# Four-layer adapter chain with LoRA, gathered weights and sign-mask product

A Trainium2 kernel in raw Bass, and a series of changes to it. Each change is traced through the code, then its result is given.

Step `t` runs layer `l` on batch item `t - l`, so up to four items are in flight; the first and last steps are unrolled and the middle ones run in a hardware loop with `t` in a register. SP loads the inputs and the weights chosen by the ids, PE transposes and multiplies into PSUM, ACT rounds operands to a high part, DVE and GPSIMD form the low remainders, and GPSIMD stores the output. Each `products` call is the sum of high-high, high-low and low-high matmuls. One semaphore per kind of per-item event counts upward with `t`, and each engine waits for the count that belongs to its item. `base_w` and `w3` get an identity added, are transposed and are split once, at the start and in step 1.

## The inputs

The reference program's inputs, by name, type and shape:

~~~text
x: float32 [8, 128, 512]
itok_B_6_15: int32 [8]
itok_B_3_7: int32 [8]
itok_B_1_14: int32 [8]
condB_coeff: float32 [8]
mask_Bx4096x4096_ik1: int32 [8, 512, 512]
L0_cond_base_weight: float32 [512, 512]
L0_cond_base_bias: float32 [512]
L0_cond_lora_A_w: float32 [32, 16, 512]
L0_cond_lora_B_w: float32 [32, 512, 16]
L1_cond_weight: float32 [8, 512, 512]
L2_cond_weight: float32 [16, 512, 512]
L3_cond_W: float32 [512, 512]
L3_cond_b: float32 [512]
~~~

## The kernel

This version passes the check below.

~~~python
from contextlib import ExitStack
import concourse.bass as bass
from concourse import mybir
ALU = mybir.AluOpType
ACT = mybir.ActivationFunctionType
F32 = mybir.dt.float32
F32R = mybir.dt.float32r
I32 = mybir.dt.int32
P = 128
Q = 32
def adapter_chain(nc, x, ids_lora, ids_w1, ids_w2, coeff, mask, base_w, base_b, lora_a, lora_b, w1, w2, w3, b3, out):
    NB, S, D = x.shape
    C = D // P
    R = lora_a.shape[1]
    KB = D // Q
    assert S == P and D == P * C and 2 * R == Q and R * C <= P
    ctx = ExitStack()
    with ctx:
        def sb(name, shape, dt=F32):
            return ctx.enter_context(nc.sbuf_tensor(name, shape, dt))
        def ps(name, shape):
            return ctx.enter_context(nc.psum_tensor(name, shape, F32))
        def sem(name):
            return ctx.enter_context(nc.semaphore(name))
        ident = sb("ident", [P, P])
        ids = sb("ids", [1, 3 * NB], I32)
        coeff_all = sb("coeff_all", [P, NB])
        bias_row = sb("bias_row", [1, 2 * D])
        bias_hi = sb("bias_hi", [1, 2 * D], F32R)
        bias_lo = sb("bias_lo", [1, 2 * D], F32R)
        ones2 = sb("ones2", [2, P], F32R)
        bias3 = sb("bias3", [2, D], F32R)
        base_raw = sb("base_raw", [P, C, D])
        w3_raw = sb("w3_raw", [P, C, D])
        base_hi = sb("base_hi", [P, C, D], F32R)
        base_lo = sb("base_lo", [P, C, D], F32R)
        w3_hi = sb("w3_hi", [P, C, D], F32R)
        w3_lo = sb("w3_lo", [P, C, D], F32R)
        w1_raw = sb("w1_raw", [P, KB, P])
        w2_raw = sb("w2_raw", [P, KB, P])
        w1_t = sb("w1_t", [P, C, D])
        w2_t = sb("w2_t", [P, C, D])
        w1_hi = sb("w1_hi", [P, C, D], F32R)
        w1_lo = sb("w1_lo", [P, C, D], F32R)
        w2_hi = sb("w2_hi", [P, C, D], F32R)
        w2_lo = sb("w2_lo", [P, C, D], F32R)
        mask_raw = sb("mask_raw", [P, C * D], I32)
        sign = sb("sign", [P, C, D], F32R)
        a_raw = sb("a_raw", [R, D])
        lora_at = sb("lora_at", [P, C, 3, 2 * R], F32R)
        b_raw = sb("b_raw", [3 * Q, KB, R])
        b_t = sb("b_t", [3 * Q, D])
        h_stack = sb("h_stack", [P, S], F32R)
        b_stack = sb("b_stack", [P, D], F32R)
        x_n = [sb(f"x{l}_n", [P, D]) for l in range(4)]
        x_hi = [sb(f"x{l}_hi", [P, C, S], F32R) for l in range(4)]
        x_lo = [sb(f"x{l}_lo", [P, C, S], F32R) for l in range(4)]
        diff = sb("diff", [P, D])
        y_n = sb("y_n", [P, D])
        ps_31 = ps("ps_31", [P, D])
        ps_sign = ps("ps_sign", [P, D])
        ps_20 = ps("ps_20", [P, D])
        ps_xt = [ps(f"ps_xt{k}", [P, C, S]) for k in range(2)]
        ps_lora = ps("ps_lora", [P, 512])
        ps_wt = [ps(f"ps_wt{k}", [P, C, P]) for k in range(2)]
        ps_h = ps_lora[0:3 * 2 * R, 0:S]
        ps_at = ps_lora[:, S:S + C * R].rearrange("p (c r) -> p c r", c=C)
        ids_ld = sem("ids_ld")
        small_ld = sem("small_ld")
        bias_put = sem("bias_put")
        base_ld = [sem(f"base_ld{k}") for k in range(C)]
        w3_ld = sem("w3_ld")
        x_ld = sem("x_ld")
        a_ld = sem("a_ld")
        b_ld = sem("b_ld")
        w1_ld = sem("w1_ld")
        w2_ld = sem("w2_ld")
        mask_ld = sem("mask_ld")
        y_st = sem("y_st")
        ident_zero = sem("ident_zero")
        ident_ok = sem("ident_ok")
        ones_ok = sem("ones_ok")
        bias_hi_ok = sem("bias_hi_ok")
        bias_lo_ok = sem("bias_lo_ok")
        diag_ok = sem("diag_ok")
        shared_tp = sem("shared_tp")
        shared_hi = sem("shared_hi")
        shared_lo = sem("shared_lo")
        x_tp = [sem(f"x{l}_tp") for l in range(4)]
        x_hi_ok = [sem(f"x{l}_hi_ok") for l in range(4)]
        x_lo_ok = [sem(f"x{l}_lo_ok") for l in range(4)]
        x_ok = [None] + [sem(f"x{l}_ok") for l in range(1, 4)]
        mm = [sem(f"mm{l}") for l in range(4)]
        a_tp = sem("a_tp")
        a_hi_ok = sem("a_hi_ok")
        a_lo_ok = sem("a_lo_ok")
        h_mm = sem("h_mm")
        h_hi_ok = sem("h_hi_ok")
        h_lo_ok = sem("h_lo_ok")
        b_tp = sem("b_tp")
        b_hi_ok = sem("b_hi_ok")
        b_lo_ok = sem("b_lo_ok")
        w1_tp = sem("w1_tp")
        w2_tp = sem("w2_tp")
        w1_hi_ok = sem("w1_hi_ok")
        w2_hi_ok = sem("w2_hi_ok")
        w1_lo_ok = sem("w1_lo_ok")
        w2_lo_ok = sem("w2_lo_ok")
        sign_ok = sem("sign_ok")
        diff_ok = sem("diff_ok")
        y_ok = sem("y_ok")
        LAST = NB + 3
        LOOP = (4, NB)
        def run_steps(eng, step):
            for t in range(LOOP[0]):
                step(t, [0 <= t - l < NB for l in range(4)])
            with eng.Fori(*LOOP) as t:
                step(t, [True] * 4)
            for t in range(LOOP[1], LAST):
                step(t, [0 <= t - l < NB for l in range(4)])
        def after(eng, s, n):
            if not isinstance(n, int) or n > 0:
                eng.wait_ge(s, n)
        halves = [(h * C // 2, (h + 1) * C // 2) for h in range(2)]
        block = ctx.enter_context(nc.Block())
        @block.sync
        def _(sp):
            def load_shared(dst, src, k, s):
                sp.dma_start(dst[:, k, :], src[k * P:(k + 1) * P, :]).then_inc(s, 16)
            sp.dma_start(x_n[0][:], x[0]).then_inc(x_ld, 16)
            for k in range(C):
                load_shared(base_raw, base_w, k, base_ld[k])
            for k, v in enumerate((ids_lora, ids_w1, ids_w2)):
                sp.dma_start(ids[:, k * NB:(k + 1) * NB], v.rearrange("(a b) -> a b", a=1)).then_inc(ids_ld, 16)
            for k, v in enumerate((base_b, b3)):
                sp.dma_start(bias_row[:, k * D:(k + 1) * D], v.rearrange("(a b) -> a b", a=1)).then_inc(small_ld, 16)
            sp.dma_start(coeff_all[:], coeff.rearrange("(a b) -> a b", a=1).broadcast_to([P, NB])).then_inc(small_ld, 16)
            sp.wait_ge(ids_ld, 3 * 16)
            def load_adapter(dst, weights, k, t, s):
                i = sp.value_load(ids[0:1, bass.ds(t + k * NB, 1)], min_val=0, max_val=weights.shape[0] - 1)
                for q in range(P // Q):
                    src = weights[bass.ds(i, 1), :, q * P:(q + 1) * P]
                    sp.dma_start(dst[q * Q:(q + 1) * Q], src.rearrange("a (k r) i -> (a r) k i", r=Q)).then_inc(s, 16)
            def step(t, on):
                if on[0]:
                    if not isinstance(t, int) or t > 0:
                        after(sp, x_tp[0], t)
                        sp.dma_start(x_n[0][:], x[bass.ds(t, 1)].rearrange("a s d -> (a s) d")).then_inc(x_ld, 16)
                    i = sp.value_load(ids[0:1, bass.ds(t, 1)], min_val=0, max_val=lora_a.shape[0] - 1)
                    after(sp, a_tp, t)
                    sp.dma_start(a_raw[:], lora_a[bass.ds(i, 1)].rearrange("a r d -> (a r) d")).then_inc(a_ld, 16)
                    after(sp, b_tp, t)
                    for q in range(3):
                        sp.dma_start(b_raw[q * Q:(q + 1) * Q],
                                     lora_b[bass.ds(i, 1)].rearrange("a (p k) r -> (a p) k r", k=KB)).then_inc(b_ld, 16)
                    after(sp, w1_tp, t * C)
                    load_adapter(w1_raw, w1, 1, t, w1_ld)
                    after(sp, w2_tp, t * C)
                    load_adapter(w2_raw, w2, 2, t, w2_ld)
                    if isinstance(t, int) and t == 0:
                        sp.wait_ge(bias_lo_ok, 1)
                        for dst, src in ((b_stack[3 * Q:3 * Q + 1], bias_hi[:, 0:D]), (b_stack[3 * Q + 1:3 * Q + 2], bias_lo[:, 0:D]),
                                         (bias3[0:1], bias_hi[:, D:2 * D]), (bias3[1:2], bias_lo[:, D:2 * D])):
                            sp.dma_start(dst.bitcast(F32), src.bitcast(F32)).then_inc(bias_put, 16)
                        for k in range(C):
                            load_shared(w3_raw, w3, k, w3_ld)
                if on[1]:
                    after(sp, sign_ok, t - 1)
                    sp.dma_start(mask_raw[:], mask[bass.ds(t - 1, 1)].rearrange("a (p c) o -> (a p) (c o)", c=C)).then_inc(mask_ld, 16)
            run_steps(sp, step)
        @block.gpsimd
        def _(pool):
            nc.gpsimd.memset(ident[:], 0.0).then_inc(ident_zero, 1)
            pool.wait_ge(ident_zero, 1)
            nc.gpsimd.affine_select(out=ident[:], in_=ident[:], compare_op=ALU.not_equal, fill=1.0, base=0,
                                    pattern=[[-1, P]], channel_multiplier=1).then_inc(ident_ok, 1)
            pool.wait_ge(ident_ok, 1)
            nc.gpsimd.memset(ones2[:].bitcast(F32), 1.0).then_inc(ones_ok, 1)
            pool.wait_ge(ones_ok, 1)
            nc.gpsimd.memset(h_stack[3 * Q:P].bitcast(F32), 1.0).then_inc(ones_ok, 1)
            pool.wait_ge(ones_ok, 2)
            def step(t, on):
                if on[3]:
                    pool.wait_ge(y_ok, t - 2)
                    pool.dma_start(out[bass.ds(t - 3, 1)].rearrange("a s d -> (a s) d"), y_n[:]).then_inc(y_st, 16)
                if on[0]:
                    for h, (a, b) in enumerate(halves):
                        pool.wait_ge(w1_hi_ok, 2 * t + h + 1)
                        nc.gpsimd.tensor_tensor(w1_lo[:, a:b], w1_t[:, a:b], w1_hi[:, a:b].bitcast(F32),
                                                ALU.subtract).then_inc(w1_lo_ok, 1)
            run_steps(pool, step)
            pool.wait_ge(y_st, 16 * NB)
        @block.scalar
        def _(act):
            act.wait_ge(small_ld, 3 * 16)
            nc.scalar.activation(bias_hi[:], bias_row[:], ACT.Copy).then_inc(bias_hi_ok, 1)
            def shared_round(dst, n):
                for k in range(C):
                    act.wait_ge(shared_tp, n + k + 1)
                    nc.scalar.activation(dst[:, :, k * P:(k + 1) * P], ps_wt[k % 2][:], ACT.Copy).then_inc(shared_hi, 1)
            def x_round(l, b):
                act.wait_ge(x_tp[l], b + 1)
                after(act, mm[l], b)
                nc.scalar.activation(x_hi[l][:], ps_xt[1 - l % 2][:], ACT.Copy).then_inc(x_hi_ok[l], 1)
            def w_round(dst, src, b, tp, used, ok):
                for h, (a, e) in enumerate(halves):
                    act.wait_ge(tp, C * b + e)
                    if h == 0:
                        after(act, used, b)
                    nc.scalar.activation(dst[:, a:e], src[:, a:e], ACT.Copy).then_inc(ok, 1)
            shared_round(base_hi, 0)
            def step(t, on):
                if on[1]:
                    x_round(1, t - 1)
                if on[3]:
                    act.wait_ge(mm[3], t - 2)
                    after(act, y_ok, t - 3)
                    nc.scalar.activation(diff[:], ps_sign[:], ACT.Copy,
                                         scale=coeff_all[:, bass.ds(t - 3, 1)]).then_inc(diff_ok, 1)
                if on[2]:
                    act.wait_ge(mask_ld, 16 * (t - 1))
                    after(act, mm[3], t - 2)
                    nc.scalar.activation(sign[:].rearrange("p c o -> p (c o)"), mask_raw[:], ACT.Copy,
                                         scale=2.0, bias=-1.0).then_inc(sign_ok, 1)
                if on[0]:
                    x_round(0, t)
                    act.wait_ge(a_tp, t + 1)
                    after(act, h_mm, t)
                    nc.scalar.activation(lora_at[:, :, :, 0:R], ps_at.unsqueeze(2).broadcast_to([P, C, 3, R]),
                                         ACT.Copy).then_inc(a_hi_ok, 1)
                if on[1]:
                    w_round(w2_hi, w2_t, t - 1, w2_tp, mm[2], w2_hi_ok)
                if on[2]:
                    x_round(3, t - 2)
                if on[0]:
                    act.wait_ge(b_tp, t + 1)
                    after(act, mm[0], t)
                    nc.scalar.activation(b_stack[0:3 * Q], b_t[:], ACT.Copy).then_inc(b_hi_ok, 1)
                    act.wait_ge(h_mm, t + 1)
                    nc.scalar.activation(h_stack[0:3 * Q], ps_h, ACT.Copy).then_inc(h_hi_ok, 1)
                    w_round(w1_hi, w1_t, t, w1_tp, mm[1], w1_hi_ok)
                    act.wait_ge(mm[0], t + 1)
                    after(act, x_ok[2], t)
                    nc.scalar.activation(x_n[1][:], ps_20[:], ACT.Copy).then_inc(x_ok[1], 1)
                if on[1]:
                    x_round(2, t - 1)
                if isinstance(t, int) and t == 1:
                    shared_round(w3_hi, C)
            run_steps(act, step)
        @block.vector
        def _(dve):
            def shared_diag(raw, k, n):
                v = raw[:, k, k * P:(k + 1) * P]
                nc.vector.tensor_tensor(v, v, ident[:], ALU.add).then_inc(diag_ok, 1)
            def shared_rest(lo, hi, n):
                for k in range(C):
                    dve.wait_ge(shared_hi, n + k + 1)
                    nc.vector.tensor_tensor(lo[:, :, k * P:(k + 1) * P], ps_wt[k % 2][:],
                                            hi[:, :, k * P:(k + 1) * P].bitcast(F32), ALU.subtract).then_inc(shared_lo, 1)
            def x_rest(l, b):
                dve.wait_ge(x_hi_ok[l], b + 1)
                nc.vector.tensor_tensor(x_lo[l][:], ps_xt[1 - l % 2][:], x_hi[l][:].bitcast(F32),
                                        ALU.subtract).then_inc(x_lo_ok[l], 1)
            def w_turn(dst, raw, b, ld, used, tp):
                dve.wait_ge(ld, 16 * (P // Q) * (b + 1))
                after(dve, used, 2 * b)
                for c in range(C):
                    nc.vector.transpose(dst[:, c, :].rearrange("p (k j) -> p k j", j=Q),
                                        raw[:].rearrange("p k (j c) -> p c k j", c=C)[:, c]).then_inc(tp, 1)
            dve.wait_ge(ident_ok, 1)
            for k in range(C):
                dve.wait_ge(base_ld[k], 16)
                shared_diag(base_raw, k, 0)
            dve.wait_ge(bias_hi_ok, 1)
            nc.vector.tensor_tensor(bias_lo[:], bias_row[:], bias_hi[:].bitcast(F32), ALU.subtract).then_inc(bias_lo_ok, 1)
            shared_rest(base_lo, base_hi, 0)
            def step(t, on):
                if on[1]:
                    w_turn(w2_t, w2_raw, t - 1, w2_ld, w2_lo_ok, w2_tp)
                    x_rest(1, t - 1)
                if on[0]:
                    dve.wait_ge(b_ld, 3 * 16 * (t + 1))
                    after(dve, b_lo_ok, t)
                    nc.vector.transpose(b_t[:].rearrange("q (p k) -> q k p", k=KB),
                                        b_raw[:].unsqueeze(2).broadcast_to([3 * Q, KB, 2, R])).then_inc(b_tp, 1)
                if on[3]:
                    dve.wait_ge(diff_ok, t - 2)
                    after(dve, y_st, 16 * (t - 3))
                    nc.vector.tensor_tensor(y_n[:], ps_31[:], diff[:], ALU.add).then_inc(y_ok, 1)
                if on[2]:
                    dve.wait_ge(mm[2], t - 1)
                    nc.vector.tensor_tensor(x_n[3][:], ps_20[:], x_n[2][:], ALU.add).then_inc(x_ok[3], 1)
                if on[0]:
                    x_rest(0, t)
                    dve.wait_ge(a_hi_ok, t + 1)
                    nc.vector.tensor_tensor(lora_at[:, :, :, R:2 * R], ps_at.unsqueeze(2).broadcast_to([P, C, 3, R]),
                                            lora_at[:, :, :, 0:R].bitcast(F32), ALU.subtract).then_inc(a_lo_ok, 1)
                    w_turn(w1_t, w1_raw, t, w1_ld, w1_lo_ok, w1_tp)
                if on[1]:
                    if on[2]:
                        dve.wait_ge(x_ok[3], t - 1)
                    dve.wait_ge(mm[1], t)
                    nc.vector.tensor_tensor(x_n[2][:], ps_31[:], x_n[1][:], ALU.add).then_inc(x_ok[2], 1)
                if on[2]:
                    x_rest(3, t - 2)
                if on[0]:
                    dve.wait_ge(b_hi_ok, t + 1)
                    nc.vector.tensor_tensor(b_stack[2 * Q:3 * Q], b_t[2 * Q:3 * Q], b_stack[2 * Q:3 * Q].bitcast(F32),
                                            ALU.subtract).then_inc(b_lo_ok, 1)
                    dve.wait_ge(h_hi_ok, t + 1)
                    nc.vector.tensor_tensor(h_stack[Q:2 * Q], ps_h[Q:2 * Q], h_stack[Q:2 * Q].bitcast(F32),
                                            ALU.subtract).then_inc(h_lo_ok, 1)
                if on[1]:
                    for h, (a, e) in enumerate(halves):
                        dve.wait_ge(w2_hi_ok, 2 * (t - 1) + h + 1)
                        nc.vector.tensor_tensor(w2_lo[:, a:e], w2_t[:, a:e], w2_hi[:, a:e].bitcast(F32),
                                                ALU.subtract).then_inc(w2_lo_ok, 1)
                    x_rest(2, t - 1)
                if isinstance(t, int) and t == 1:
                    dve.wait_ge(w3_ld, 16 * C)
                    for k in range(C):
                        shared_diag(w3_raw, k, C)
                    shared_rest(w3_lo, w3_hi, C)
            run_steps(dve, step)
        @block.tensor
        def _(pe):
            def shared_turn(raw, n):
                for k in range(C):
                    pe.wait_ge(diag_ok, n + k + 1)
                    after(pe, shared_lo, n + k - 1)
                    for c in range(C):
                        last = nc.tensor.transpose(ps_wt[k % 2][:, c, :], raw[:, k, c:D:C], ident[:])
                    last.then_inc(shared_tp, 1)
            def x_turn(l):
                for c in range(C):
                    last = nc.tensor.transpose(ps_xt[1 - l % 2][:, c, :], x_n[l][:, c:D:C], ident[:])
                last.then_inc(x_tp[l], 1)
            def products(dst, l, hi, lo, closes=True):
                for c in range(C):
                    nc.tensor.matmul(dst, x_hi[l][:, c], hi[:, c], start=(c == 0), stop=False)
                    nc.tensor.matmul(dst, x_hi[l][:, c], lo[:, c], start=False, stop=False)
                    last = nc.tensor.matmul(dst, x_lo[l][:, c], hi[:, c], start=False, stop=(closes and c == C - 1))
                return last
            pe.wait_ge(ident_ok, 1)
            shared_turn(base_raw, 0)
            def step(t, on):
                if on[3]:
                    pe.wait_ge(x_lo_ok[3], t - 2)
                    if isinstance(t, int) and t == 3:
                        pe.wait_ge(shared_lo, 2 * C)
                    products(ps_31[:], 3, w3_hi, w3_lo, closes=False)
                    nc.tensor.matmul(ps_31[:], ones2[:], bias3[:], start=False, stop=True)
                    pe.wait_ge(sign_ok, t - 2)
                    after(pe, diff_ok, t - 3)
                    for c in range(C):
                        nc.tensor.matmul(ps_sign[:], x_hi[3][:, c], sign[:, c], start=(c == 0), stop=False)
                        last = nc.tensor.matmul(ps_sign[:], x_lo[3][:, c], sign[:, c], start=False, stop=(c == C - 1))
                    last.then_inc(mm[3], 1)
                if on[1]:
                    pe.wait_ge(x_ok[1], t)
                    x_turn(1)
                if on[2]:
                    pe.wait_ge(x_lo_ok[2], t - 1)
                    pe.wait_ge(w2_lo_ok, 2 * (t - 1))
                    products(ps_20[:], 2, w2_hi, w2_lo).then_inc(mm[2], 1)
                if on[0]:
                    pe.wait_ge(a_ld, 16 * (t + 1))
                    pe.wait_ge(x_ld, 16 * (t + 1))
                    x_turn(0)
                    for c in range(C):
                        last = nc.tensor.transpose(ps_at[:, c, :], a_raw[:, c:D:C], ident[0:R, 0:R])
                    last.then_inc(a_tp, 1)
                if on[1]:
                    pe.wait_ge(x_lo_ok[1], t)
                    pe.wait_ge(w1_lo_ok, 2 * t)
                    if on[3]:
                        pe.wait_ge(y_ok, t - 2)
                    products(ps_31[:], 1, w1_hi, w1_lo).then_inc(mm[1], 1)
                if on[2]:
                    pe.wait_ge(x_ok[3], t - 1)
                    x_turn(3)
                if on[0]:
                    pe.wait_ge(x_lo_ok[0], t + 1)
                    pe.wait_ge(a_lo_ok, t + 1)
                    for c in range(C):
                        a = lora_at[:, c].rearrange("p n r -> p (n r)")
                        nc.tensor.matmul(ps_h, a, x_hi[0][:, c], start=(c == 0), stop=False)
                        last = nc.tensor.matmul(ps_h, a, x_lo[0][:, c], start=False, stop=(c == C - 1))
                    last.then_inc(h_mm, 1)
                    if isinstance(t, int) and t == 0:
                        pe.wait_ge(shared_lo, C)
                        pe.wait_ge(ones_ok, 2)
                        pe.wait_ge(bias_put, 4 * 16)
                    products(ps_20[:], 0, base_hi, base_lo, closes=False)
                    pe.wait_ge(h_lo_ok, t + 1)
                    pe.wait_ge(b_lo_ok, t + 1)
                    nc.tensor.matmul(ps_20[:], h_stack[0:3 * Q + 2], b_stack[0:3 * Q + 2],
                                     start=False, stop=True).then_inc(mm[0], 1)
                if on[1]:
                    pe.wait_ge(x_ok[2], t)
                    x_turn(2)
                if isinstance(t, int) and t == 1:
                    shared_turn(w3_raw, C)
            run_steps(pe, step)
_INS = ['x', 'itok_B_6_15', 'itok_B_3_7', 'itok_B_1_14', 'condB_coeff', 'mask_Bx4096x4096_ik1',
        'L0_cond_base_weight', 'L0_cond_base_bias', 'L0_cond_lora_A_w', 'L0_cond_lora_B_w',
        'L1_cond_weight', 'L2_cond_weight', 'L3_cond_W', 'L3_cond_b']
def kernel(**inputs):
    import numpy as _np
    import concourse.bacc as _bacc
    from concourse import mybir as _mybir
    from concourse.bass_utils import run_bass_kernel_spmd as _run
    nc = _bacc.Bacc("TRN2", target_bir_lowering=False, num_devices=1)
    arrays, args = {}, []
    for name in _INS:
        a = _np.ascontiguousarray(inputs[name])
        arrays[f"in_{name}_dram"] = a
        args.append(nc.dram_tensor(f"in_{name}_dram", a.shape, _mybir.dt.from_np(a.dtype), kind="ExternalInput").ap())
    shape = inputs['x'].shape
    args.append(nc.dram_tensor("out_0_dram", shape, _mybir.dt.from_np(_np.dtype('float32')), kind="ExternalOutput").ap())
    adapter_chain(nc, *args)
    r = _run(nc, [arrays], core_ids=[0])
    return r.results[0]["out_0_dram"]
~~~

## The check

Each version is built for the chip and then run in the instruction-level simulator with its race detector on. The run must end, and the outputs must be finite and agree with the reference within bounds. A version can fail by a data race (a PSUM bank conflict among them), a semaphore race, a deadlock, NaN or inf, wrong values, a read of memory that it has not written, or a refusal by the build. The simulator fills memory that was never written with NaN and refuses most reads of bytes that still belong to an earlier tile.

## Change 1, to the kernel above

~~~diff
--- before.py
+++ after.py
@@ -110,7 +110,7 @@
         diff_ok = sem("diff_ok")
         y_ok = sem("y_ok")
         LAST = NB + 3
-        LOOP = (4, NB)
+        LOOP = (3, NB)
         def run_steps(eng, step):
             for t in range(LOOP[0]):
                 step(t, [0 <= t - l < NB for l in range(4)])
@@ -364,9 +364,9 @@
                     pe.wait_ge(w2_lo_ok, 2 * (t - 1))
                     products(ps_20[:], 2, w2_hi, w2_lo).then_inc(mm[2], 1)
                 if on[0]:
-                    pe.wait_ge(a_ld, 16 * (t + 1))
                     pe.wait_ge(x_ld, 16 * (t + 1))
                     x_turn(0)
+                    pe.wait_ge(a_ld, 16 * (t + 1))
                     for c in range(C):
                         last = nc.tensor.transpose(ps_at[:, c, :], a_raw[:, c:D:C], ident[0:R, 0:R])
                     last.then_inc(a_tp, 1)
~~~

The hardware loop now starts at step 3 rather than step 4, so that step runs with a register `t`, and PE's wait on `a_ld` moves from before `x_turn(0)` to after it. Two things are to be checked: whether `w3_hi` and `w3_lo` are complete before PE's first `products` call on them, and whether every read of `a_raw` by PE still follows its `a_ld` wait.

At step 3 `t` is a register, so `isinstance(t, int) and t == 3` is false and `pe.wait_ge(shared_lo, 2 * C)` is not emitted. Ahead of the first `products(ps_31[:], 3, w3_hi, w3_lo, closes=False)` stands `pe.wait_ge(x_lo_ok[3], t - 2)`, a count of 1, given by `x_rest(3, 0)` in DVE's step 2.

DVE wrote the last columns of `w3_lo` at the end of step 1, after waiting for `shared_hi` at 2C, which ACT reaches only with all of `w3_hi` written. DVE's queue is strict FIFO, and `x_rest(3, 0)`, which raises `x_lo_ok[3]`, runs after that subtract. Both tensors are therefore complete at count 1.

PE reads `a_raw` only in the C transposes into `ps_at`. `x_turn(0)` reads `x_n[0]`, behind its own `x_ld` wait, and writes `ps_xt[1]`. The `a_ld` wait for `16 * (t + 1)`, the sum of SP's t + 1 loads, now stands directly before those C transposes and covers every read.

Verdict: it passes the check.

Result: the version passed the check.

## Change 2, on top of change 1

~~~diff
--- before.py
+++ after.py
@@ -297,8 +297,6 @@
                                             lora_at[:, :, :, 0:R].bitcast(F32), ALU.subtract).then_inc(a_lo_ok, 1)
                     w_turn(w1_t, w1_raw, t, w1_ld, w1_lo_ok, w1_tp)
                 if on[1]:
-                    if on[2]:
-                        dve.wait_ge(x_ok[3], t - 1)
                     dve.wait_ge(mm[1], t)
                     nc.vector.tensor_tensor(x_n[2][:], ps_31[:], x_n[1][:], ALU.add).then_inc(x_ok[2], 1)
                 if on[2]:
@@ -364,9 +362,9 @@
                     pe.wait_ge(w2_lo_ok, 2 * (t - 1))
                     products(ps_20[:], 2, w2_hi, w2_lo).then_inc(mm[2], 1)
                 if on[0]:
+                    pe.wait_ge(a_ld, 16 * (t + 1))
                     pe.wait_ge(x_ld, 16 * (t + 1))
                     x_turn(0)
-                    pe.wait_ge(a_ld, 16 * (t + 1))
                     for c in range(C):
                         last = nc.tensor.transpose(ps_at[:, c, :], a_raw[:, c:D:C], ident[0:R, 0:R])
                     last.then_inc(a_tp, 1)
~~~

The change removes DVE's wait on `x_ok[3]` before it writes `x_n[2]`, and puts PE's `a_ld` wait back ahead of `x_turn(0)`. Two things are to be checked: whether DVE's add into `x_n[3]` has finished reading `x_n[2]` before `x_n[2]` is rewritten, and whether PE's previous `x_turn(2)` has finished reading `x_n[2]` before that same write.

The add `nc.vector.tensor_tensor(x_n[3][:], ps_20[:], x_n[2][:], ALU.add)` reads `x_n[2]`, raises `x_ok[3]` and first runs in DVE's step 2. Later in that step the add into `x_n[2]` overwrites the buffer, with `dve.wait_ge(mm[1], t)`, a count of 2, directly before it.

Before PE raises `mm[1]` to 2, the latest DVE event it has waited for is `x_lo_ok[1]` at 2, from `x_rest(1, 1)`, which DVE issues ahead of the `x_n[3]` add. PE asks for `x_ok[3]` only afterwards, at `x_turn(3)`. DVE's waits in between, on `x_hi_ok[0]`, `a_hi_ok`, `w1_ld` and `w1_lo_ok`, have producers that do not wait on `x_ok[3]` either. No semaphore orders the read before the write.

PE's previous `x_turn(2)` is in step 1, and the products behind `mm[1]` at 2 are in step 2. PE completes matmuls in program order, so that read is covered; the unordered pair is DVE's own.

Verdict: it fails with a data race.

Result: the version failed with a data race.

~~~text
RaceCondition: Single-core race (core 0)
WRITE(x2_n) without proper synchronization with prior op READ(x2_n) which is DVE instruction #51, but this WRITE is only synchronized with DVE instructions through #49.
Prior Instruction I-781 : DVE TensorTensor wait:S[mm2]>=1 out=[dt.float32@x3_n_set:[[512, 128], [1, 512]]] in=[dt.float32@ps_20_set:[[512, 128], [1, 512]], dt.float32@x2_n_set:[[512, 128], [1, 512]]] op=AluOpType.add  update:S[x3_ok]++1
Current Instruction I-793 : DVE TensorTensor wait:S[mm1]>=2 out=[dt.float32@x2_n_set:[[512, 128], [1, 512]]] in=[dt.float32@ps_31_set:[[512, 128], [1, 512]], dt.float32@x1_n_set:[[512, 128], [1, 512]]] op=AluOpType.add  update:S[x2_ok]++1
~~~

## Change 3, to the kernel above

~~~diff
--- before.py
+++ after.py
@@ -285,6 +285,7 @@
                                         b_raw[:].unsqueeze(2).broadcast_to([3 * Q, KB, 2, R])).then_inc(b_tp, 1)
                 if on[3]:
                     dve.wait_ge(diff_ok, t - 2)
+                    dve.wait_ge(mm[3], t - 2)
                     after(dve, y_st, 16 * (t - 3))
                     nc.vector.tensor_tensor(y_n[:], ps_31[:], diff[:], ALU.add).then_inc(y_ok, 1)
                 if on[2]:
@@ -317,7 +318,7 @@
                                                 ALU.subtract).then_inc(w2_lo_ok, 1)
                     x_rest(2, t - 1)
                 if isinstance(t, int) and t == 1:
-                    dve.wait_ge(w3_ld, 16 * C)
+                    dve.wait_ge(w3_ld, 16)
                     for k in range(C):
                         shared_diag(w3_raw, k, C)
                     shared_rest(w3_lo, w3_hi, C)
~~~

DVE gains a wait on `mm[3]` before it forms `y_n`, and its wait on `w3_ld` before the `w3_raw` diagonal adds drops from `16 * C` to 16. Two things are to be checked: whether all C chunks of `w3_raw` have landed before `shared_diag` and `shared_turn` access them, and whether `mm[3]` can reach `t - 2` without PE first needing that step's `y_ok`.

Each of the C loads of `w3_raw` adds 16 to `w3_ld`, and SP issues them in step 0. Earlier in DVE's step 1, `w_turn(w1_t, w1_raw, t, w1_ld, w1_lo_ok, w1_tp)` waits for `w1_ld` at 16 * 4 * 2 = 128, all eight loads issued by then; the last four are from SP's step 1, behind the `w3` loads. A 128-row chunk and a 32-row piece both split over 16 DMA engines. The Trainium skill's page "DMA: Bandwidth & Descriptors" says an engine's semaphore increment lands only after every earlier write from that engine. At 128 all C chunks have landed, before `shared_diag`. PE's `shared_turn` reads chunk k only after `diag_ok` reaches C + k + 1, raised by those adds.

In step t PE raises `mm[3]` to `t - 2` after waits on `x_lo_ok[3]`, `sign_ok` and `diff_ok` at `t - 3`. Its `pe.wait_ge(y_ok, t - 2)` comes later, before layer 1's products. ACT also waits for `mm[3]` at `t - 2` before raising `diff_ok` to `t - 2`, so DVE's added wait is already met when reached.

Verdict: it passes the check.

Result: the version passed the check.
